# A change to a kernel

A Trainium2 kernel in raw Bass. Each change is traced through the code before it is run; then its result is given, and at the end why.

## The inputs

From the reference program:

~~~python
kernel_name = 'mk_seq_preln_d2_jaxref_r8_4b84d8'
~~~

The reference program's inputs, by name, type and shape:

~~~text
L0_attn_in_features: float32 [16, 256, 128]
L0_attn_Wq: float32 [128, 128]
L0_attn_Wk: float32 [128, 128]
L0_attn_Wv: float32 [128, 128]
L0_attn_Wo: float32 [128, 128]
L0_ffn_router_w: float32 [128, 8]
L0_ffn_router_b: float32 [8]
L0_ffn_w1: float32 [8, 128, 512]
L0_ffn_b1: float32 [8, 512]
L0_ffn_w2: float32 [8, 512, 128]
L0_ffn_b2: float32 [8, 128]
L1_attn_wq: float32 [64, 128]
L1_attn_wk: float32 [64, 128]
L1_attn_wv: float32 [64, 128]
L1_attn_wo: float32 [128, 64]
L1_ffn_w_gate: float32 [128, 8]
L1_ffn_b_gate: float32 [8]
L1_ffn_W1: float32 [8, 128, 512]
L1_ffn_b1: float32 [8, 512]
L1_ffn_W2: float32 [8, 512, 128]
L1_ffn_b2: float32 [8, 128]
~~~

## The kernel

This version passes the check below. Parts that the changes do not touch are left out, as marked.

~~~python
import concourse.bass as bass
from concourse import mybir
from concourse.alu_op_type import AluOpType as ALU
from contextlib import ExitStack
F32 = mybir.dt.float32
BF16 = mybir.dt.bfloat16
I32 = mybir.dt.int32
ACT = mybir.ActivationFunctionType
AX = mybir.AxisListType
P = 128
NSEQ, S, D = 16, 256, 128
TPS = S // P
NT = NSEQ * TPS
H, DH = 16, 8
# ... lines 15 to 17 left out
E = 8
ROUTED = ((0, 6), (6, 8), (14, 8))
LATE = 22
HANDED = 4
YRING = 8
KS = NPART * NPART * DH
KM = KS + NPART
MASKED = -1e30
def counts(value):
    return not isinstance(value, int) or value > 0
def value(eng, v):
    return v if isinstance(v, int) else eng.to_reg(v)
def load_pack(nc, sp, t, dram, w):
    sp.dma_start(t["wpack0"][:, :, 0:PK], dram[f"wpack{w}"]).then_inc(t["packs_loaded"], 16)
    sp.dma_start(t["wpack0"][:, :, PK:PK + D], dram[f"b2r{w}"].unsqueeze(0).to_broadcast([P, E, D])).then_inc(t["packs_loaded"], 16)
def head_of(u, j):
    return 8 * (u // 2) + 2 * j + u % 2
def scatter_rows(nc, t, scattered, k, i):
    nc.gpsimd.indirect_dma_start(out=t["queue0"], out_offset=bass.IndirectOffsetOnAxis(ap=t["rseats"][:, k, i:i + 1], axis=0),
                                 in_=t["rxr"][:, i, k, :], in_offset=None).then_inc(scattered, 16)
def causal_attention(nc, t, dram, scratch):
    NU = 12
    NB = 4
    LEAD = 3
    EARLY = LEAD * TPS
    WR, LD = 1, NPART + NPART * NPART
    x, mean, rstd = t["x"], t["mean"], t["rstd"]
    with ExitStack() as ctx:
        def sb(name, shape, dt):
            return ctx.enter_context(nc.sbuf_tensor(name, shape, dt))
        def sem(name):
            return ctx.enter_context(nc.semaphore(name))
# ... lines 50 to 56 stand in the diff
        mres = sb("mres", [P, TPS, H], F32)
        mpad = sb("mpad", [P, TPS, P], BF16)
        mparts = mpad[:, :, 0:NPART * H].rearrange("p s (a h) -> p s a h", h=H)
        mT = sb("mT", [NPART * H, S], BF16)
        pT = [sb(f"pT{u}", [P, 3 * 512], F32) for u in range(NQ)]
        oT = [sb(f"oT{i}", [P, NQ // 2, S], F32) for i in range(2)]
        rcp = sb("rcp", [P, TPS, H], F32)
        on = sb("on", [P, TPS, D], F32)
        turn = sb("turn", [P, NQ], F32)
        onT = sb("onT", [D, S], F32)
        rxr, rseats, top, filled, cst = t["rxr"], t["rseats"], t["top"], t["filled"], t["cst"]
        rxrT = [sb(f"rxrT{i}", [D, 512], F32) for i in range(2)]
        rlg, rcand, rl2, rcmax = sb("rlg", [P, 8, E], F32), sb("rcand", [P, 8, E], F32), sb("rl2", [P, 8, E], F32), sb("rcmax", [P, 8], F32)
        rpick, rplace, rposf = sb("rpick", [P, 17, E], BF16), sb("rplace", [P, 16, E], F32), sb("rposf", [P, 16], F32)
        qst, kst, vaug = t["qst"], t["kst"], t["vaug"]
        ident, identb = t["ident"], t["identb"]
        max_ps = ctx.enter_context(nc.psum_tensor("max_ps", [P, 2, 512], F32))
        sc_ps = ctx.enter_context(nc.psum_tensor("sc_ps", [P, 3, 512], F32))
        av_ps = ctx.enter_context(nc.psum_tensor("av_ps", [P, 512], F32))
        mix_ps = ctx.enter_context(nc.psum_tensor("mix_ps", [P, 2, 512], F32))
        xn_ready, xnT_done, xnT_ready = sem("xn_ready"), sem("xnT_done"), sem("xnT_ready")
        qk_done, part1_ready, resid_ready = sem("qk_done"), sem("part1_ready"), sem("resid_ready")
        part2_ready, parts_ready = sem("part2_ready"), sem("parts_ready")
        parts_stored = [sem(f"parts_stored{i}") for i in range(2)]
        stack_loaded = [sem(f"stack_loaded{i}") for i in range(NB)]
        def transfers(c, r, n, k):
            return (c + (n - r)) * (k * 16 // n)
        unit_done, unit_reduced = sem("unit_done"), sem("unit_reduced")
        msplit, mparts_ready = sem("msplit"), sem("mparts_ready")
        mT_done, mT_ready, mrows_loaded = sem("mT_done"), sem("mT_ready"), sem("mrows_loaded")
        v_done, v_ready = sem("v_done"), sem("v_ready")
        scores_done, probs_ready, probs_causal, av_done, oT_ready = sem("scores_done"), sem("probs_ready"), sem("probs_causal"), sem("av_done"), sem("oT_ready")
        o_done, rcp_ready, on_ready = sem("o_done"), sem("rcp_ready"), sem("on_ready")
        onT_done, onT_ready, out_done, x_added = sem("onT_done"), sem("onT_ready"), sem("out_done"), sem("x_added")
        stats_done = sem("stats_done")
# ... lines 92 to 98 stand in the diff
        r_lg_done, r_lg_read, r_picked, r_ranked = sem("r_lg_done"), sem("r_lg_read"), sem("r_picked"), sem("r_ranked")
        r_rank_read, r_seated, scattered = sem("r_rank_read"), sem("r_seated"), t["scattered"]
        def stage(b):
            return (b // 4 - 1, "ABCD"[b % 4]) if b >= 4 else (-1, "")
        def half(g, h):
            first, n = ROUTED[g]
            return (first, 4) if h == 0 else (first + 4, n - 4)
        def bank_of(c):
            return 1 - c % 2 if isinstance(c, int) and c < LEAD else 1
        def v_bank(c):
            return 0 if isinstance(c, int) and c == 0 else 1
        def unit_heads(k):
            return (0, 4 * k, 4) if k < 4 else (1, 2 * (k - 4), 2)
        block = ctx.enter_context(nc.Block(no_gpsimd_drain=True))
        def stack_free(eng, c, r, shifted):
            stored, read = transfers(c, r % 2, 2, WR), NQ * (c - 3)
            eng.wait_ge(parts_stored[r % 2], stored)
            if counts(shifted):
                eng.wait_ge(mrows_loaded, shifted * 16)
            if counts(read):
                eng.wait_ge(scores_done, read)
        def load_keys(eng, c, r):
            for i in range(NPART):
                rows = slice(NPART * i * DH, NPART * (i + 1) * DH)
                eng.dma_start(kst[r][rows, :, :], scratch[r % 2][1].rearrange("a d h s -> (a d) (h s)")).then_inc(stack_loaded[r], 16)
        def load_queries(eng, c, r):
            for i in range(NPART):
                for a in range(NPART):
                    rows = slice((NPART * i + a) * DH, (NPART * i + a + 1) * DH)
                    eng.dma_start(qst[r][rows, :, :], scratch[r % 2][0, i].rearrange("d h s -> d (h s)")).then_inc(stack_loaded[r], 16)
        def run(eng, body, prologue, tail):
            prologue()
            for b in range(NSEQ):
                body(b, b % NB, s1=b + LEAD < NSEQ, s2=b + 1 < NSEQ, s4=b > 0)
            tail(NSEQ - 1, (NSEQ - 1) % NB)
        @block.tensor
        def _(pe):
            def transpose_x(c, r, normed):
                pe.wait_ge(xn_ready, c + 1)
                if counts(normed):
                    pe.wait_ge(on_ready, normed * 2)
                if isinstance(c, int) and c == 0:
                    pe.wait_ge(ident_ready, 2)
                before = c - 1 if isinstance(c, int) and c < LEAD else c
                if counts(before):
                    pe.wait_ge(resid_ready, before)
                for s in range(TPS):
                    last = nc.tensor.transpose(mix_ps[:, bank_of(c), s * P:(s + 1) * P], xn[:, s, :], ident[:])
                last.then_inc(xnT_done, 1)
            def turn_rows(b, g, h, pair):
                first, n = half(g, h)
                i = first + 2 * pair
                if 2 * pair >= n:
                    return
                bank = 1 - pair
                pe.wait_ge(r_xr_ready, i + 2)
# ... lines 155 to 160 stand in the diff
            def turned(b):
                g, at = stage(b)
                return sum(half(g, at == "C")) // 2 if at in ("B", "C") else 0
            def logits(b, g, h):
                first, n = half(g, h)
                pe.wait_ge(r_xrT_ready, turned(b))
                pe.wait_ge(consts_loaded, 16 * 10)
                for k in range(n):
                    last = nc.tensor.matmul(mix_ps[:, 0, k * E:(k + 1) * E], rxrT[h][:, k * P:(k + 1) * P], t["wr0"][:],
                                            start=True, stop=True)
                last.then_inc(r_lg_done, 1)
            def rank(g):
                J = 2 * ROUTED[g][1]
                pe.wait_ge(r_picked, g + 1)
                out = mix_ps[:, 0, 0:(J + 1) * E].rearrange("p (j e) -> p j e", e=E)
                nc.tensor.matmul(out.rearrange("p j e -> p (j e)"), t["before"][:], rpick[:, 0:J + 1, :].rearrange("p j e -> p (j e)"),
                                 start=True, stop=False, skip_group_check=True)
                for j in range(J):
                    last = nc.tensor.matmul(out[:, j + 1:J + 1, :], t["onesb"][:],
                                            rpick[:, j:j + 1, :].to_broadcast([P, J - j, E]), start=False, stop=(j == J - 1),
                                            skip_group_check=True)
                last.then_inc(r_ranked, 1)
            def project_qk(c, r):
                g, at = stage(c - LEAD)
                if at in ("B", "C"):
                    pe.wait_ge(r_xrT_ready, half(g, at == "C")[0] // 2 + 1)
                pe.wait_ge(xnT_ready, c + 1)
                if isinstance(c, int) and c == 0:
                    pe.wait_ge(wqk_loaded, 32)
                nc.tensor.matmul(mix_ps[:, bank_of(c), 0:S], t["wq0"][:], xnT[r][:], start=True, stop=True)
                nc.tensor.matmul(mix_ps[:, bank_of(c), S:2 * S], t["wk0"][:], xnT[r][:], start=True, stop=True).then_inc(qk_done, 1)
            def project_v(c, r, normed, projected):
                if turned(c - 1):
                    pe.wait_ge(r_xrT_ready, turned(c - 1))
                pe.wait_ge(xnT_ready, c + 1)
# ... lines 196 to 246 left out
            def values(c, r, u):
                if u == 0:
                    pe.wait_ge(v_ready, 2 * (c + 1))
                pe.wait_ge(probs_causal, c * NQ + u + 1)
                if u == 0 and counts(c):
                    pe.wait_ge(oT_ready, c)
                col = (u // 2) * S
                for j in range(4):
                    nc.tensor.matmul(av_ps[32 * j:32 * j + 32, col:col + S], vaug[r % 2][:, 0, head_of(u, j), :], pT[u][:, j * S:(j + 1) * S],
                                     start=(u % 2 == 0), stop=False, tile_position=(0, 32 * j), skip_group_check=True)
                for j in range(4):
                    last = nc.tensor.matmul(av_ps[32 * j:32 * j + 32, col + P:col + S], vaug[r % 2][:, 1, head_of(u, j), :],
                                            pT[u][:, 4 * S + j * P:4 * S + (j + 1) * P], start=False, stop=(u % 2 == 1),
                                            tile_position=(0, 32 * j), skip_group_check=True)
                last.then_inc(av_done, 1)
# ... lines 262 to 270 left out
            def t_v(c):
                return c + 2 if not isinstance(c, int) else min(c + 2, NSEQ)
            def transpose_on(c):
                pe.wait_ge(on_ready, 2 * (c + 1))
                for s in range(TPS):
                    last = nc.tensor.transpose(mix_ps[:, 0, s * P:(s + 1) * P], on[:, s, :], ident[:])
                last.then_inc(onT_done, 1)
            def project_out(c):
                if turned(c + 1):
                    pe.wait_ge(r_xrT_ready, turned(c + 1))
                pe.wait_ge(onT_ready, c + 1)
                for s in range(TPS):
                    last = nc.tensor.matmul(mix_ps[:, 0, S + s * P:S + (s + 1) * P], onT[:, s * P:(s + 1) * P],
                                            t["wo0"][:], start=True, stop=True)
                last.then_inc(out_done, 1)
            def prologue():
                transpose_x(0, 0, 0)
                transpose_x(1, 1, 0)
                project_qk(0, 0)
                project_qk(1, 1)
                transpose_x(2, 2, 0)
                project_qk(2, 2)
                project_v(0, 0, 0, 2)
                pe.wait_ge(ident_ready, 3)
                for k in range(NU):
                    unit(0, 0, k)
                transpose_max(0)
            def body(b, r, s1=True, s2=True, s4=True):
                before, after, later = (r - 1) % NB, (r + 1) % NB, (r + LEAD) % NB
                projected = b + LEAD + 1 if s1 else NSEQ
                g, at = stage(b)
                def next_units(*ks):
                    if s2:
# ... lines 304 to 329 stand in the diff
                if s1:
# ... lines 331 to 338 stand in the diff
                if s4:
                    project_out(b - 1)
                if at == "B":
                    logits(b, g, 0)
                if at == "C":
                    logits(b, g, 1)
# ... lines 345 to 355 stand in the diff
            run(pe, body, prologue, tail)
        @block.scalar
        def _(act):
            def copy_xT(c, r):
                act.wait_ge(xnT_done, c + 1)
                if counts(c - NB + 1):
                    act.wait_ge(v_done, c - NB + 1)
# ... lines 363 to 368 stand in the diff
                    act.wait_ge(parts_stored[r % 2], transfers(c - 2, r % 2, 2, WR))
                nc.scalar.copy(parts[r % 2][:, :, 0, :], mix_ps[:, bank_of(c), :].rearrange("p (w s) -> p w s", w=2)).then_inc(part1_ready, 1)
            def copy_mT(c, r):
                act.wait_ge(mT_done, c + 1)
                if counts(c * 16):
                    act.wait_ge(mrows_loaded, c * 16)
                nc.scalar.copy(mT[:], max_ps[:, 0, :].bitcast(BF16)[0:NPART * H, 0:S]).then_inc(mT_ready, 1)
            def exp(c, u):
                act.wait_ge(scores_done, c * NQ + u + 1)
                if counts((c - 1) * NQ + u + 1):
                    act.wait_ge(av_done, (c - 1) * NQ + u + 1)
                nc.scalar.activation(pT[u][:], sc_ps[:].rearrange("p a s -> p (a s)"), ACT.Exp,
                                     scale=float(DH) ** -0.5).then_inc(probs_ready, 1)
            def take_oT(c, r):
                act.wait_ge(av_done, NQ * (c + 1))
                nc.scalar.copy(oT[r % 2][:].rearrange("p u s -> p (u s)"), av_ps[:]).then_inc(oT_ready, 1)
            def copy_onT(c):
                act.wait_ge(onT_done, c + 1)
                if counts(c):
                    act.wait_ge(out_done, c)
                nc.scalar.copy(onT[:], mix_ps[:, 0, 0:S]).then_inc(onT_ready, 1)
            def route_deviations(g):
                first, n = ROUTED[g]
                act.wait_ge(r_var_ready, g + 1)
                nc.scalar.activation(ntmp[:, 4, first:first + n], ntmp[:, 3, first:first + n], ACT.Sqrt, bias=t["eps"][:]).then_inc(r_std_ready, 1)
                nc.scalar.activation(idle[:], t["eps"][:], ACT.Exp)
            def take_rows(g, h, pair):
                first, n = half(g, h)
                i = first + 2 * pair
                if 2 * pair >= n:
                    return
                act.wait_ge(r_xrT_done, i // 2 + 1)
# ... lines 401 to 408 left out
                act.wait_ge(v_done, c + 1)
                if counts(NQ * (c - 1)):
                    act.wait_ge(av_done, NQ * (c - 1))
                pairs = vaug[r % 2][:].rearrange("p s (g i) w -> p (s g) i w", i=2)
                for i in range(2):
                    nc.scalar.copy(pairs[:, :, i, (DH + 1) * i:(DH + 1) * i + DH],
                                   mix_ps[:, v_bank(c), 0:S].rearrange("p (g i d) -> p g i d", i=2, d=DH)[:, :, i, :]).then_inc(v_ready, 1)
            def standard_deviations(n, tiles):
                act.wait_ge(var_ready, n)
                nc.scalar.activation(ntmp[:, 4, tiles], ntmp[:, 3, tiles], ACT.Sqrt, bias=t["eps"][:]).then_inc(std_ready, 1)
            def prologue():
                act.wait_ge(eps_ready, 1)
                nc.scalar.activation(idle[:], t["eps"][:], ACT.Sqrt)
                act.wait_ge(ones_ready, 1)
                for c in range(NB):
                    act.dma_start(kst[c][KS:KM, :, :].rearrange("a h s -> a (h s)").rearrange("a (n k) -> a n k", k=P),
                                  ones_row[:].unsqueeze(1).to_broadcast([NPART, H * S // P, P])).then_inc(ones_loaded, 16)
                standard_deviations(1, slice(0, EARLY))
                copy_xT(0, 0)
                copy_xT(1, 1)
                first_part(0, 0)
                first_part(1, 1)
                copy_xT(2, 2)
                stack_free(act, 0, 0, 0)
                load_queries(act, 0, 0)
                act.wait_ge(vaug_ready, 6)
                take_v(0, 0)
                first_part(2, 2)
                standard_deviations(2, slice(EARLY, NT))
                copy_mT(0, 0)
            def body(b, r, s1=True, s2=True, s4=True):
# ... lines 440 to 460 stand in the diff
                if at == "C":
                    take_rows(g, 1, 1)
                if s1:
                    first_part(b + LEAD, (r + LEAD) % NB)
                exp(b, 2)
                exp(b, 3)
                if s2:
                    take_v(b + 1, (r + 1) % NB)
                    copy_mT(b + 1, (r + 1) % NB)
            def tail(b, r):
                take_oT(b, r)
                copy_onT(b)
            run(act, body, prologue, tail)
        @block.vector
        def _(dve):
            def token_stats(first, end, closes):
                for i in range(first, end):
                    last = nc.vector.bn_stats(stats[:, i, :], x[:, i, :])
                if closes:
                    last.then_inc(scaling, 1)
            def scales(n, first, end):
                ts = slice(first, end)
                me, m2e, mo, m2o = stats[:, ts, 1], stats[:, ts, 2], stats[:, ts, 4], stats[:, ts, 5]
                dve.wait_ge(scaling, 4 * n - 3)
                nc.vector.tensor_tensor(mean[:, ts], me, mo, ALU.add)
                nc.vector.tensor_tensor(ntmp[:, 0, ts], me, mo, ALU.subtract)
                nc.vector.tensor_tensor(ntmp[:, 1, ts], m2e, m2o, ALU.add).then_inc(scaling, 1)
                dve.wait_ge(scaling, 4 * n - 2)
                nc.vector.tensor_scalar(mean[:, ts], mean[:, ts], 0.5, None, ALU.mult)
                nc.vector.scalar_tensor_tensor(out=ntmp[:, 2, ts], in0=ntmp[:, 0, ts], scalar=0.25, in1=ntmp[:, 0, ts],
                                               op0=ALU.mult, op1=ALU.mult).then_inc(scaling, 1)
                dve.wait_ge(scaling, 4 * n - 1)
                nc.vector.scalar_tensor_tensor(out=ntmp[:, 3, ts], in0=ntmp[:, 1, ts], scalar=1.0 / D, in1=ntmp[:, 2, ts],
                                               op0=ALU.mult, op1=ALU.add).then_inc(var_ready, 1)
                dve.wait_ge(std_ready, n)
                nc.vector.reciprocal(rstd[:, ts], ntmp[:, 4, ts]).then_inc(scaling, 1)
                dve.wait_ge(scaling, 4 * n)
            def normalise(c):
                if counts(c):
                    dve.wait_ge(xnT_done, c)
                for s in range(TPS):
                    i = c * TPS + s
                    last = nc.vector.tensor_scalar(xn[:, s, :], x[:, bass.ds(i, 1), :].rearrange("p a d -> p (a d)"),
                                                   mean[:, bass.ds(i, 1)], rstd[:, bass.ds(i, 1)], ALU.subtract, ALU.mult)
                last.then_inc(xn_ready, 1)
# ... lines 506 to 561 left out
            def route_scales(g):
# ... lines 563 to 566 left out
                dve.wait_ge(xn_ready, (first + n) // TPS)
                nc.vector.tensor_tensor(mean[:, ts], me, mo, ALU.add)
                nc.vector.tensor_tensor(ntmp[:, 0, ts], me, mo, ALU.subtract)
                link(nc.vector.tensor_tensor(ntmp[:, 1, ts], m2e, m2o, ALU.add))
                nc.vector.tensor_scalar(mean[:, ts], mean[:, ts], 0.5, None, ALU.mult)
# ... lines 572 to 575 left out
            def route_inverse(g):
                first, n = ROUTED[g]
                dve.wait_ge(r_std_ready, g + 1)
                link(nc.vector.reciprocal(rstd[:, first:first + n], ntmp[:, 4, first:first + n]))
            def route_rows(g, lo, hi):
                first, n = ROUTED[g]
                for i in range(first + lo, first + min(hi, n)):
                    nc.vector.tensor_scalar(rxr[:, i, 0, 0:D], x[:, i, :], mean[:, i:i + 1], rstd[:, i:i + 1],
# ... lines 584 to 627 left out
                link(nc.vector.tensor_tensor(rplace[:, 0:J, :], rplace[:, 0:J, :], rpick[:, 0:J, :], ALU.mult))
                link(nc.vector.reduce_sum(rposf[:, 0:J], rplace[:, 0:J, :], axis=AX.X))
                nc.vector.tensor_copy(rseats[:, :, first:first + n], rposf[:, 0:J].rearrange("p (k t) -> p k t", k=2)).then_inc(r_seated, 1)
                dve.wait_ge(r_seated, g + 1)
            def take_constants():
                dve.wait_ge(consts_loaded, 16 * 10)
                nc.vector.tensor_copy(t["before"][:], t["tri"][:, 0:P])
                nc.vector.tensor_copy(t["onesb"][:], t["tri"][:, P:2 * P])
                nc.vector.tensor_copy(rxr[:, :, :, D:D + 1].bitcast(I32).rearrange("p t k a -> p t (k a)"), t["ids"][:])
                nc.vector.memset(rpick[:], 0.0)
                o = E + NTHR + n_tiles(2)
                link(nc.vector.tensor_copy(filled[:], cst[:, o:o + E]))
            def prologue():
                nc.vector.memset(t["eps"][:], EPS).then_inc(eps_ready, 1)
                nc.vector.memset(mpad[:], 0.0)
                for va in vaug:
                    nc.vector.memset(va[:], 0.0).then_inc(vaug_ready, 1)
                dve.wait_ge(vaug_ready, 2)
                for va in vaug:
                    for i in range(2):
                        nc.vector.memset(va[:].rearrange("p s (g i) w -> p (s g) i w", i=2)[:, :, i, (DH + 1) * i + DH:(DH + 1) * i + DH + 1], 1.0).then_inc(vaug_ready, 1)
                dve.wait_ge(x_early, 16)
                token_stats(0, EARLY, 1)
                scales(1, 0, EARLY)
                normalise(0)
                normalise(1)
                residual(0, 0)
                normalise(2)
                residual(1, 1)
                dve.wait_ge(x_rest, 16)
                token_stats(EARLY, (EARLY + NT) // 2, 0)
# ... lines 659 to 664 stand in the diff
                for k in range(NU):
                    reduce_unit(0, k)
                split_max(0)
            def body(b, r, s1=True, s2=True, s4=True):
                def next_units(*ks):
                    if s2:
                        for k in ks:
                            reduce_unit(b + 1, k)
                g, at = stage(b)
                if b == 1:
# ... lines 675 to 682 stand in the diff
                next_units(2, 3, 4, 5)
                if at == "A" and g:
                    seat(g - 1)
                if at == "D":
                    first_top(g)
                next_units(6)
                if at == "A":
                    route_inverse(g)
                    route_rows(g, 0, 1)
                if at == "B":
                    route_rows(g, 4, 6)
                if at == "D":
                    first_pick(g)
                next_units(7)
                if s1:
                    residual(b + LEAD, (r + LEAD) % NB)
                if at == "A":
                    route_rows(g, 1, 2)
                if at == "D":
                    second_top(g)
                next_units(8)
                if at == "A":
                    route_rows(g, 2, 4)
                if at == "B":
                    route_rows(g, 6, 8)
                if at == "D":
                    second_pick(g)
                next_units(9, 10, 11)
                if s2:
                    split_max(b + 1)
                if at == "B":
                    take_logits(g, 0)
                if at == "C":
                    take_logits(g, 1)
                if b == NSEQ - 1:
# ... lines 718 to 722 left out
                if s4:
# ... lines 724 to 730 left out
        def _(pool):
# ... lines 732 to 753 left out
            def prologue():
# ... lines 755 to 764 left out
                for c in range(LEAD):
                    other_parts(c, c)
            def body(b, r, s1=True, s2=True, s4=True):
# ... lines 768 to 775 left out
                if s1:
                    other_parts(b + LEAD, (r + LEAD) % NB)
                drop_future(b, 3)
                if at in ("A", "B", "C") and g:
# ... lines 780 to 786 left out
        def _(sp):
# ... lines 788 to 803 left out
            def prologue():
                xv = dram["x"].rearrange("(t p) d -> p t d", p=P)
                sp.dma_start(x[:, 0:EARLY, :], xv[:, 0:EARLY, :]).then_inc(x_early, 16)
                for name in ("wq0", "wk0"):
                    sp.dma_start(t[name][:], dram[name]).then_inc(wqk_loaded, 16)
                sp.dma_start(x[:, EARLY:NT, :], xv[:, EARLY:NT, :]).then_inc(x_rest, 16)
# ... lines 810 to 824 left out
            def body(b, r, s1=True, s2=True, s4=True):
                if s1:
                    store_parts(b + LEAD, (r + LEAD) % NB)
                if s2:
                    load_rows(b + 1, (r + 1) % NB)
                if b == NSEQ - 2:
                    sp.wait_ge(scores_done, NQ * b)
                    load_pack(nc, sp, t, dram, 0)
                if s1:
                    load_stack(b + LEAD, (r + LEAD) % NB, b + 2)
# ... lines 835 to 837 left out
CAP = NT * P
# ... lines 839 to 843 left out
def n_tiles(slots):
    return 2 * (((slots * NT * P - E) // RT + E + 1) // 2)
# ... lines 846 to 949 left out
def experts(nc, t, dram, ys):
    GT = NT - LATE
# ... lines 952 to 955 left out
    SLOTS = NSEQ + 4
    ts = slice(LATE, NT)
    pads, tidx, ident, wpack = t["pads"], t["tidx"], t["ident"], t["wpack0"]
    queue = (t["queue0"], t["queue1"])
    x, mean, rstd, stats, ntmp, top, filled, cst = (t[n] for n in ("x", "mean", "rstd", "stats", "ntmp", "top", "filled", "cst"))
# ... lines 961 to 964 left out
    with ExitStack() as ctx:
        def sb(name, shape, dt=F32):
            return ctx.enter_context(nc.sbuf_tensor(f"{name}_e", shape, dt))
        def ring(name, shape, n=2, dt=F32):
            return [sb(f"{name}{i}", shape, dt) for i in range(n)]
        def ps(name, shape):
            return ctx.enter_context(nc.psum_tensor(f"{name}_e", shape, F32))
        def sem(name):
            return ctx.enter_context(nc.semaphore(f"{name}_e"))
# ... lines 974 to 976 left out
        back = sb("back", [P, 2, LATE, D])
        flat = back[:].rearrange("p k t d -> p (k t d)")
        xrT = [flat[:, h * 4 * P:(h + 1) * 4 * P] for h in range(3)]
        lg1, cand1, l2 = (sb(n, [P, GT, E]) for n in ("lg1", "cand1", "l2"))
        cmax1, pick1 = sb("cmax1", [P, GT]), sb("pick1", [P, J + 1, E], BF16)
        place1, posf1, gtmp = sb("place1", [P, J, E]), sb("posf1", [P, J]), sb("gtmp", [P, 3, NT])
        AT, B, BT, centre, wrc = sb("AT", [D, D]), sb("B", [D, WL]), sb("BT", [D, D]), sb("centre", [D, D]), sb("wrc", [D, E])
        xn, xnT = ring("xn", [P, TPS, D]), ring("xnT", [D, S])
        g_sb, t1, m_sb = ring("g", [D, D]), ring("t1", [D, D]), ring("m", [D, WL + E])
        shift, turn = sb("shift", [P, NT]), sb("turn", [P, 2 * len(LATER) + 1])
        terms, lg, gexp, gsum = sb("terms", [P, NT, 2 * E]), sb("lg", [P, NT, E]), sb("gexp", [P, 8, E]), sb("gsum", [P, 8])
        cand, cmax = sb("cand", [P, 8, E]), sb("cmax", [P, 8])
        pick, place, posf = sb("pick", [P, 9, E], BF16), sb("place", [P, 8, E]), sb("posf", [P, 8])
# ... lines 990 to 996 left out
        xt_loaded = [sem(f"xt_loaded{i}") for i in range(XRING)]
        y_stored = t["y_stored"]
        xT_done, xT_ready, w_ready, go_ready, biased = sem("xT_done"), sem("xT_ready"), sem("w_ready"), sem("go_ready"), sem("biased")
        h_done, hT_ready, y_done, y_ready, step = sem("h_done"), sem("hT_ready"), sem("y_done"), sem("y_ready"), sem("step")
        var1_ready, std1_ready = sem("var1_ready"), sem("std1_ready")
        xr1_ready, both_ready, xrT_done, xrT_ready = sem("xr1_ready"), sem("both_ready"), sem("xrT_done"), sem("xrT_ready")
        lg1_done, picked1, ranked1, seated1, gate1_exp = sem("lg1_done"), sem("picked1"), sem("ranked1"), sem("seated1"), sem("gate1_exp")
        weighed, added, combined = sem("weighed"), sem("added"), sem("combined")
        var_ready, std_ready, shift_ready = sem("var_ready"), sem("std_ready"), sem("shift_ready")
        centre_ready, ab_done, ab_ready = sem("centre_ready"), sem("ab_done"), sem("ab_ready")
        xn_ready, g_done, xg_ready, t1_done, t1_ready = sem("xn_ready"), sem("g_done"), sem("xg_ready"), sem("t1_done"), sem("t1_ready")
        m_done, m_ready, o_done, x_added = sem("m_done"), sem("m_ready"), sem("o_done"), sem("x_added")
        xr_ready, picked, ranked, seated = sem("xr_ready"), sem("picked"), sem("ranked"), sem("seated")
        gate_in, gate_exp, gated = sem("gate_in"), sem("gate_exp"), sem("gated")
# ... lines 1011 to 1041 left out
        def _(pool):
            last_place = [pool.to_reg(2 * NT * P - 1), pool.to_reg(NT * P - 1)]
# ... lines 1044 to 1097 left out
        def _(sp):
# ... lines 1099 to 1133 left out
            def load_back(c):
                first, n = PIECES[c]
                if c == FIRST_PIECES:
                    sp.wait_ge(combined, NT - LATE)
# ... lines 1138 to 1161 left out
        def _(dve):
# ... lines 1163 to 1194 left out
            def late_scales():
                me, m2e, mo, m2o = (stats[:, ts, k] for k in (1, 2, 4, 5))
                nc.vector.tensor_tensor(mean[:, ts], me, mo, ALU.add)
                nc.vector.tensor_tensor(ntmp[:, 0, ts], me, mo, ALU.subtract)
                link(nc.vector.tensor_tensor(ntmp[:, 1, ts], m2e, m2o, ALU.add))
                nc.vector.tensor_scalar(mean[:, ts], mean[:, ts], 0.5, None, ALU.mult)
# ... lines 1201 to 1204 left out
            def late_rows():
                dve.wait_ge(std1_ready, 1)
                link(nc.vector.reciprocal(rstd[:, ts], ntmp[:, 4, ts]))
                for i in range(LATE, NT):
                    nc.vector.tensor_scalar(rxr[:, i, 0, 0:D], x[:, i, :], mean[:, i:i + 1], rstd[:, i:i + 1],
# ... lines 1210 to 1248 left out
            def scales(first, n):
                tt = slice(first, first + n)
                me, m2e, mo, m2o = stats[:, tt, 1], stats[:, tt, 2], stats[:, tt, 4], stats[:, tt, 5]
                nc.vector.tensor_tensor(mean[:, tt], me, mo, ALU.add)
                nc.vector.tensor_tensor(ntmp[:, 0, tt], me, mo, ALU.subtract)
                link(nc.vector.tensor_tensor(ntmp[:, 1, tt], m2e, m2o, ALU.add))
                nc.vector.tensor_scalar(mean[:, tt], mean[:, tt], 0.5, None, ALU.mult)
                link(nc.vector.scalar_tensor_tensor(out=ntmp[:, 2, tt], in0=ntmp[:, 0, tt], scalar=0.25, in1=ntmp[:, 0, tt],
                                                    op0=ALU.mult, op1=ALU.mult))
                nc.vector.scalar_tensor_tensor(out=ntmp[:, 3, tt], in0=ntmp[:, 1, tt], scalar=1.0 / D, in1=ntmp[:, 2, tt],
                                               op0=ALU.mult, op1=ALU.add).then_inc(var_ready, 1)
            def inverse(n, first, k):
                dve.wait_ge(std_ready, n + 1)
                link(nc.vector.reciprocal(rstd[:, first:first + k], ntmp[:, 4, first:first + k]))
            def normalise(i):
                if i >= 2:
                    dve.wait_ge(g_done, i - 1)
                for s in range(TPS):
                    j = i * TPS + s
                    last = nc.vector.tensor_scalar(xn[i % 2][:, s, :], x[:, j, :], mean[:, j:j + 1], rstd[:, j:j + 1], ALU.subtract, ALU.mult)
                last.then_inc(xn_ready, 1)
# ... lines 1270 to 1281 left out
            def choose(g):
# ... lines 1283 to 1285 left out
                nc.vector.scalar_tensor_tensor(out=shift[:, tt], in0=mean[:, tt], scalar=-1.0, in1=rstd[:, tt],
                                               op0=ALU.mult, op1=ALU.mult).then_inc(shift_ready, 1)
                link(nc.vector.tensor_tensor(src, src, over_e(rstd[:, tt]), ALU.mult))
# ... lines 1289 to 1317 left out
            def slot(i):
# ... lines 1319 to 1321 left out
                if i + 1 < NSEQ:
                    normalise(i + 1)
# ... lines 1324 to 1332 left out
                if 0 <= i - 1 < NSEQ:
                    last = add_x(i - 1)
                    if i in routed:
                        link(last)
                        dve.wait_ge(xn_ready, i)
# ... lines 1338 to 1343 left out
            def first_work(i):
# ... lines 1345 to 1375 left out
                if i == SLOT - 1:
                    combine_rows(2)
                    inverse(0, 0, TPS * SCALED[0][1])
                    normalise(0)
# ... lines 1380 to 1427 left out
        def _(act):
# ... lines 1429 to 1433 left out
            def relu(i):
# ... lines 1435 to 1437 left out
                for s in range(2):
                    act.wait_ge(h_done, i * 2 + s + 1)
                    for c in range(FC):
                        last = nc.scalar.activation(hT[i % 2][:, s, c, :], h_ps[h_bank(i)][:, s, c * RT:(c + 1) * RT],
                                                    ACT.Relu, bias=wb[i % 4][:, s, FF + c:FF + c + 1])
# ... lines 1443 to 1452 left out
            def take_products():
                act.wait_ge(ab_done, 1)
                nc.scalar.copy(AT[:], l_ps[:, 0:D])
                nc.scalar.mul(B[:, 0:D], l_ps[:, D:2 * D], (3.0 / DL) ** 0.5)
# ... lines 1457 to 1460 left out
            def take_router():
                act.wait_ge(ab_done, 2)
                nc.scalar.copy(B[:, D:WL], l_ps[:, 3 * D + E:3 * D + 2 * E]).then_inc(ab_ready, 1)
# ... lines 1464 to 1467 left out
            def deviations(n, first, k):
                act.wait_ge(var_ready, n + 1)
                nc.scalar.activation(ntmp[:, 4, first:first + k], ntmp[:, 3, first:first + k], ACT.Sqrt, bias=t["eps"][:]).then_inc(std_ready, 1)
# ... lines 1471 to 1486 left out
            def route_rows(h):
                g, first, n = halves[h]
                act.wait_ge(shift_ready, g + 1)
                for j in range(first, first + n):
                    nc.scalar.activation(rxr[:, j, 0, 0:D], rxr[:, j, 1, 0:D], ACT.Identity, bias=shift[:, j:j + 1], scale=rstd[:, j:j + 1]).then_inc(xr_ready, 1)
# ... lines 1492 to 1496 left out
            def slot(i):
                if i < NSEQ:
                    take_xg(i)
                if 0 <= i - 1 < NSEQ:
# ... lines 1501 to 1507 left out
                if i < NSEQ:
# ... lines 1509 to 1521 left out
            nc.scalar.activation(ntmp[:, 4, ts], ntmp[:, 3, ts], ACT.Sqrt, bias=t["eps"][:]).then_inc(std1_ready, 1)
# ... lines 1523 to 1561 left out
        def _(pe):
# ... lines 1563 to 1592 left out
            def turn_rows(h):
                first, n = CUTS[h]
                pe.wait_ge(xr1_ready, first + n)
                if h:
                    pe.wait_ge(xrT_ready, h)
                for k in range(n):
                    last = nc.tensor.transpose(l_ps[:, k * P:(k + 1) * P], rxr[:, LATE + first + k, 0, 0:D], ident[:])
                last.then_inc(xrT_done, 1)
# ... lines 1601 to 1607 left out
            def rank_late():
                pe.wait_ge(picked1, 1)
                nc.tensor.matmul(ranks1.rearrange("p j e -> p (j e)"), t["before"][:], pick1[:].rearrange("p j e -> p (j e)"),
# ... lines 1611 to 1626 left out
            def turn(i):
                pe.wait_ge(xn_ready, i + 1)
# ... lines 1629 to 1632 left out
                for s in range(TPS):
                    nc.tensor.transpose(x_ps[:, s * P:(s + 1) * P], xn[i % 2][:, s, :], ident[:])
                for s in range(TPS):
                    last = nc.tensor.matmul(g_ps, xn[i % 2][:, s, :], xn[i % 2][:, s, :], start=(s == 0), stop=(s == TPS - 1))
# ... lines 1637 to 1640 left out
            def second_product(i):
# ... lines 1642 to 1646 left out
                nc.tensor.matmul(m_ps, t1[i % 2][:], B[:], start=True, stop=True).then_inc(m_done, 1)
# ... lines 1648 to 1654 left out
            def rank(g):
# ... lines 1656 to 1662 left out
                nc.tensor.matmul(out.rearrange("p j e -> p (j e)"), t["before"][:], pick[:, 0:n + 1, :].rearrange("p j e -> p (j e)"),
# ... lines 1664 to 1668 left out
            def slot_begin(i):
                if i < NSEQ:
                    turn(i)
                if 0 <= i - 1 < NSEQ:
                    second_product(i - 1)
            def slot_end(i):
                if i < NSEQ:
                    first_product(i)
                if 0 <= i - 1 < NSEQ:
# ... lines 1678 to 1681 left out
            for i in range(NI1 + 1):
# ... lines 1683 to 1696 left out
                if i == 0:
                    turn_rows(0)
                    turn_rows(1)
                if i == 1:
                    turn_rows(2)
# ... lines 1702 to 1723 left out
def program(nc, dram):
    ys = nc.dram_tensor("expert_rows", (2 * NT * P, D), F32).ap()
    scratch = [nc.dram_tensor(f"parts_scratch{i}", (2, NPART, DH, H, S), BF16).ap() for i in range(2)]
    with ExitStack() as ctx:
# ... lines 1728 to 1736 left out
        alloc(ctx, ("x", [P, NT, D], F32), ("stats", [P, NT, 6], F32), ("mean", [P, NT], F32), ("rstd", [P, NT], F32),
              ("ntmp", [P, 5, NT], F32), ("eps", [P, 1], F32), ("ident", [P, P], F32), ("identb", [P, P], BF16),
              ("wr0", [D, E], F32), ("br0", [P, E], F32), ("wr1", [D, E], F32), ("br1", [P, E], F32),
              ("cst", [P, NCST], F32), ("ids", [P, NT, 2], I32), ("tri", [P, 2 * P], F32), ("before", [P, P], BF16), ("onesb", [P, P], BF16),
              ("wq1", [DL, D], F32), ("wkv1", [DL, 2 * D], F32), ("wo1", [DL, D], F32),
              ("gates", [P, 2, NT], F32), ("pads", [P, 2 * NIT], I32), ("tidx", [P, 2, 2 * NIT], I32), ("tails", [P, E], I32), ("nothing", [P, 2 * (D + 1)], F32),
              ("rxr", [P, NT, 2, D + 1], F32), ("rseats", [P, 2, NT], mybir.dt.uint32), ("top", [P, 2, NT], F32), ("filled", [P, E], F32), ("wpack0", [P, E, PK + D], F32))
# ... lines 1744 to 1755 left out
def kernel(**inputs):
# ... lines 1757 to 1774 left out
    arrays = {
        "x": lay(x.reshape(NT * P, D)),
# ... lines 1777 to 1786 left out
        "ids": lay(_np.arange(2)[None, None, :] * (NT * P) + _np.arange(NT)[None, :, None] * P + _np.arange(P)[:, None, None]).astype(_np.int32),
# ... lines 1788 to 1790 left out
    dram["out"] = nc.dram_tensor("out_x", (NT * P, D), F32, kind="ExternalOutput").ap()
# ... lines 1792 to 1794 left out
~~~

## The check

Each version is built for the chip and then run in the instruction-level simulator with its race detector on. The run must end, and the outputs must be finite and agree with the reference within bounds. A version can fail by a data race, a semaphore race, a deadlock, NaN or inf, wrong values, a read of memory that it has not written, or a refusal by the build. The simulator fills memory that was never written with NaN and refuses most reads of bytes that still belong to an earlier tile.

## Change 1, to the kernel above

~~~diff
--- before.py
+++ after.py
@@ -50,7 +50,7 @@
         xn = sb("xn", [P, TPS, D], F32)
         xnT = [sb(f"xnT{i}", [D, S], F32) for i in range(NB)]
         parts = [sb(f"parts{i}", [P, 2, NPART, S], BF16) for i in range(2)]
-        idle = sb("idle", [P, 1], F32)
+        idle, offset = sb("idle", [P, 1], F32), sb("offset", [P, NT], F32)
         resid = sb("resid", [P, 2, S], F32)
         ones_row = sb("ones_row", [NPART, P], BF16)
         mx = sb("mx", [P, TPS, H], F32)
@@ -92,7 +92,7 @@
         x_early, x_rest, wqk_loaded, wvo_loaded, consts_loaded = sem("x_early"), sem("x_rest"), sem("wqk_loaded"), sem("wvo_loaded"), sem("consts_loaded")
         blank, ident_ready, ones_ready, vaug_ready, eps_ready = sem("blank"), sem("ident_ready"), sem("ones_ready"), sem("vaug_ready"), sem("eps_ready")
         ones_loaded = sem("ones_loaded")
-        scaling, var_ready, std_ready = sem("scaling"), sem("var_ready"), sem("std_ready")
+        scaling, var_ready, std_ready, offset_ready = sem("scaling"), sem("var_ready"), sem("std_ready"), sem("offset_ready")
         stats, ntmp = t["stats"], t["ntmp"]
         r_step, r_var_ready, r_std_ready, r_xr_ready = sem("r_step"), sem("r_var_ready"), sem("r_std_ready"), sem("r_xr_ready")
         r_xrT_done, r_xrT_ready, r_both_ready = sem("r_xrT_done"), sem("r_xrT_ready"), sem("r_both_ready")
@@ -155,6 +155,9 @@
                 pe.wait_ge(on_ready, 2 * b)
                 if bank == 1:
                     pe.wait_ge(resid_ready, min(b + LEAD, NSEQ))
+                    pe.wait_ge(xnT_ready, min(b + LEAD + 1, NSEQ))
+                else:
+                    pe.wait_ge(onT_ready, b)
                 for k in range(2):
                     last = nc.tensor.transpose(mix_ps[:, bank, S + k * P:S + (k + 1) * P], rxr[:, i + k, 0, 0:D], ident[:])
                 last.then_inc(r_xrT_done, 1)
@@ -304,26 +307,23 @@
                         for k in ks:
                             unit(b + 1, after, k)
                 if s4:
-                    values(b - 1, before, 3)
                     transpose_max(b)
                 next_units(0, 1)
                 if s4:
                     transpose_o(b - 1, before)
                 next_units(2, 3)
+                if s1:
+                    transpose_x(b + LEAD, later, b)
+                if s4:
+                    transpose_on(b - 1)
                 scores(b, r, 0)
                 next_units(4)
                 if at == "B":
                     turn_rows(b, g, 0, 0)
+                    turn_rows(b, g, 0, 1)
                 if at == "C":
                     turn_rows(b, g, 1, 0)
-                if s1:
-                    transpose_x(b + LEAD, later, b)
-                if at == "B":
-                    turn_rows(b, g, 0, 1)
-                if at == "C":
                     turn_rows(b, g, 1, 1)
-                if s4:
-                    transpose_on(b - 1)
                 next_units(5)
                 scores(b, r, 1)
                 next_units(6)
@@ -331,8 +331,8 @@
                     project_qk(b + LEAD, later)
                 next_units(7)
                 scores(b, r, 2)
+                next_units(8)
                 values(b, r, 0)
-                next_units(8)
                 values(b, r, 1)
                 scores(b, r, 3)
                 next_units(9, 10)
@@ -345,11 +345,11 @@
                 if at == "D":
                     rank(g)
                 next_units(11)
-                values(b, r, 2)
                 if s2:
                     project_v(b + 1, after, b, projected)
+                values(b, r, 2)
+                values(b, r, 3)
             def tail(b, r):
-                values(b, r, 3)
                 transpose_o(b, r)
                 transpose_on(b)
                 project_out(b)
@@ -363,6 +363,13 @@
                 if counts(c - NB + 1):
                     act.wait_ge(qk_done, c - NB + 1)
                 nc.scalar.copy(xnT[r][:], mix_ps[:, bank_of(c), 0:S]).then_inc(xnT_ready, 1)
+            def normalise(c):
+                act.wait_ge(offset_ready, 1)
+                act.wait_ge(xnT_done, c)
+                for s in range(TPS):
+                    i = c * TPS + s
+                    last = nc.scalar.activation(xn[:, s, :], x[:, i, :], ACT.Identity, bias=offset[:, i:i + 1], scale=rstd[:, i:i + 1])
+                last.then_inc(xn_ready, 1)
             def first_part(c, r):
                 act.wait_ge(qk_done, c + 1)
                 if counts(c - 1):
@@ -440,21 +447,23 @@
                 g, at = stage(b)
                 if s4:
                     take_oT(b - 1, (r - 1) % NB)
+                if s1:
+                    normalise(b + LEAD)
                 if at == "A":
                     route_deviations(g)
                 if at == "B":
                     second_rows(g, 0)
                 if at == "C":
                     second_rows(g, 1)
-                exp(b, 0)
                 if s1:
                     copy_xT(b + LEAD, (r + LEAD) % NB)
+                if s4:
+                    copy_onT(b - 1)
+                exp(b, 0)
                 if at == "B":
                     take_rows(g, 0, 0)
                 if at == "C":
                     take_rows(g, 1, 0)
-                if s4:
-                    copy_onT(b - 1)
                 exp(b, 1)
                 if at == "B":
                     take_rows(g, 0, 1)
@@ -659,6 +668,8 @@
                 residual(2, 2)
                 token_stats((EARLY + NT) // 2, NT, 1)
                 scales(2, EARLY, NT)
+                nc.vector.scalar_tensor_tensor(out=offset[:, EARLY:NT], in0=mean[:, EARLY:NT], scalar=-1.0, in1=rstd[:, EARLY:NT],
+                                               op0=ALU.mult, op1=ALU.mult).then_inc(offset_ready, 1)
                 nc.vector.memset(t["nothing"][:], 0.0)
                 nc.vector.memset(t["pads"][:], 0.0)
                 nc.vector.memset(t["tables"][-1][:], 0.0)
@@ -675,8 +686,6 @@
                     take_constants()
                 if at == "A":
                     route_scales(g)
-                if s1:
-                    normalise(b + LEAD)
                 next_units(0, 1)
                 if s4:
                     normalise_o(b - 1)
~~~

### Trace

1. The hunks, in order.
 - `offset` [P, NT] F32 is added in SBUF.
 - Semaphore `offset_ready` is added.
 - `turn_rows` gains waits: `xnT_ready` for bank 1, `onT_ready` for bank 0.
 - PE body: `transpose_x` (mix_ps bank 1) and `transpose_on` (bank 0) move ahead of `scores(b, r, 0)` and both `turn_rows`; `values(b-1, before, 3)` goes.
 - `values(b, r, 0)` moves after unit 8.
 - `project_v` precedes `values(b, r, 2)`, and `values(b, r, 3)` joins the body and leaves the tail.
 - ACT gains `normalise`, writing `xn` from `x`, `offset`, `rstd`.
 - ACT body: `normalise(b + LEAD)` is added; `copy_xT` and `copy_onT` precede `exp(b, 0)`.
 - The DVE prologue writes `offset[:, EARLY:NT]`.
 - The DVE body loses `normalise(b + LEAD)`.

2. Space and legality. `offset` adds 128 bytes per partition, a small growth. The new activation takes SBUF tiles [P, 128] and two [P, 1] fp32 operands; the Trainium skill's ScalarE page gives `func(scale * in + bias)` with per-partition pointers. With offset = -mean·rstd the result is (x-mean)·rstd up to rounding. Identity is among the filler functions of every table set. Legal.

3. Who writes `offset`? The first ACT use is c = 3, tiles 6 and 7; the last is c = 15, tiles 30 and 31. EARLY = 6, so 6:32 covers them. The DVE instruction follows `dve.wait_ge(scaling, 4 * n)`, which covers the reciprocal just before it. `mean` was finished by the earlier scaling waits. Its completion increments `offset_ready`, and ACT waits for 1, so `rstd` and the x_rest load, both waited on by DVE earlier, are ordered too.

4. Is `xn` overwritten too soon? DVE still writes it for c = 0, 1, 2. ACT at b = 0 waits `xnT_done >= 3`, meaning `transpose_x(2)` has read it, and that transpose waited `xn_ready >= 3`. At b = 6, c = 9 waits for 9, with `transpose_x(8)` in PE body 5. At b = 12, c = 15 waits for 15. `xn_ready` changes its incrementing engine only after reaching 3, so wait c+1 has one way to be met.

5. Do later writes to `rstd` race with ACT's reads? `route_scales(g)` waits `xn_ready >= (first + n)//TPS`: 3, 7, 11 at b = 4, 8, 12. Those are exactly the sequences owning tiles 0..5, 6..13, 14..21. `rstd` is rewritten in `route_inverse` afterwards on DVE. At b = 8 ACT may be reading tiles 22 and 23 (c = 11), which are disjoint. At b = 12 it reads 30 and 31. `offset` is a separate buffer, never rewritten. This closes on the `xn_ready` wait, now a cross-engine one.

6. The removed DVE `normalise` carried `dve.wait_ge(xnT_done, c)`. Could `normalise_o` have needed it for `on`? Even the old wait, for `transpose_x(b+2)`, did not cover `transpose_on(b-2)`, which came later in PE body b-1. That read lies ahead of `transpose_o(b-1)`, on whose result `normalise_o(b-1)` acts; the skill's PSUM page has matmuls complete in program order. Nothing is lost there.

7. `transpose_x(b+3)` earlier in bank 1. It waits `xn_ready` b+4, `on_ready` 2b and `resid_ready` b+3. The normalised output of b-1 and the residual of b+2 are therefore finished. At b = 0 it needs `resid_ready` 3, given by prologue `residual(2, 2)`. The increment's internals are left out, but the wait itself is unchanged.

8. `transpose_on(b-1)` earlier in bank 0, columns 0:256. Could ranks in columns 0:136, or logits, still be unread at b = 8? It waits `on_ready >= 16`, from `normalise_o(7)`, after units 0 and 1 on DVE. `take_logits` is at the end of an earlier DVE body. The lines that read the ranks are left out; `seat(g-1)` stands after units 2..5. In the old order `transpose_on` stood before unit 5 on PE, so no PE wait ahead of it could depend on a read behind unit 5's reduction without a deadlock. The passing code must read the ranks before `on_ready` 16, and that wait still stands.

9. Bank conflicts with `turn_rows`. At b = 5, `transpose_x(8)` lands in bank 1 and ACT copies it. The first pair, also bank 1, now waits `xnT_ready >= min(9, 16)`, copy 8 complete. The second pair, bank 0, waits `onT_ready >= 5`, `copy_onT(4)` complete. At b = 13 the first wait is 16, supplied by `copy_xT(15)` at b = 12. At b = 6, g = 0, the second pair has n = 2 and returns. Afterwards `project_qk` and `project_out` wait on `r_xrT_ready`, so ACT's `take_rows` is clear of both banks' next writes.

10. Deadlock, PE against ACT, at b = 5. ACT needs `av_done` 20 for `take_oT(4)`, supplied by PE's previous body, which now ends in `values(4, 3)`. ACT then normalises 8. PE goes through units 0..3 and `transpose_o(4)` (served by `take_oT`), then `transpose_x(8)` and `transpose_on(4)` (served by DVE's `normalise_o`, after units 0 and 1). ACT does `copy_xT(8)` and `copy_onT(4)`; the latter wants `out_done >= 4`, from PE body 4. PE has issued `scores(5, 0)` before `turn_rows`, so ACT's `exp(5, 0)` needs nothing later. `take_rows` pair 0, `exp(5, 1)`, then pair 1: PE issues both pairs before scores 1, and the second needs only `copy_onT`, which precedes all of these. No cycle.

11. At an A stage, b = 8, ACT waits in `route_deviations` before `copy_xT`. DVE's `route_scales` is at its body start and wants `xn_ready >= 7`, long met. DVE needs no `copy_xT` of this body for it. Closed.

12. `values` order. u runs 0, 1, 2, 3 in each body, once for each of 16 sequences, so `av_done` reaches 64. The start at u = 2 clears bank bits after columns 0:S have finished accumulation. `exp(c, u)` waits for the previous sequence's same u. `values(b, 3)` needs `exp(b, 3)`, ahead of `take_v(b+1)` on ACT, and pool's `drop_future(b, 3)`; neither needs a later PE instruction. `copy_mT(b+1)` needs the next body's `transpose_max`, but all PE needs for `values(b, 3)` precedes that copy.

13. `project_v(b+1)` before `values(b, 2)`: `take_v(b+1)` writes `vaug[(b+1)%2]` after `av_done >= 4b`, while values of b read the other buffer. At b = 15, s2 is false and only the values run. The tail then waits for 64, already supplied.

14. `copy_xT(b+3)` overwrites xnT of b-1; it keeps `v_done >= b` and `qk_done >= b`. `x` tiles of c are altered only after c's own output product, long after ACT's read.

15. No fault is found. The riskiest access is ACT's read of `rstd` beside DVE's routing rewrite, closed by `dve.wait_ge(xn_ready, (first + n) // TPS)`; next is the earlier bank 0 transpose, closed by `on_ready`. The remaining doubt is in omitted waits. The forecast is a pass.

Verdict before the run: it passes the check (chance of passing: 82 in 100).

### Result

The version passed the check.

## Why change 1 passed

A near version failed with a data race:

~~~text
PsumBankConflict: PSUM bank conflict (core 0): Activation READ(mix_ps) and the earlier PE WRITE(mix_ps) both use PSUM bank 7, partitions 0-31, and nothing orders them: the earlier instruction is PE instruction #713 and engine Activation is only synchronized with PE instructions through #708.
Prior Instruction I-995 :  PE Matmult out=[dt.float32@mix_ps_set+896:[[1024, 128], [1, 128]]] in=[dt.float32@ident_set:[[128, 128], [1, 128]], dt.float32@rxr_set+258:[[8256, 128], [1, 128]]] start_tensor_calc=True stop_tensor_calc=True is_transpose=True tile_size=(128, 128) tile_position=(0, 0)  update:S[r_xrT_done]++1
[cut]
~~~

From that version to this one:

~~~diff
--- before.py
+++ after.py
@@ -156,4 +156,7 @@
                 if bank == 1:
                     pe.wait_ge(resid_ready, min(b + LEAD, NSEQ))
+                    pe.wait_ge(xnT_ready, min(b + LEAD + 1, NSEQ))
+                else:
+                    pe.wait_ge(onT_ready, b)
                 for k in range(2):
                     last = nc.tensor.transpose(mix_ps[:, bank, S + k * P:S + (k + 1) * P], rxr[:, i + k, 0, 0:D], ident[:])
@@ -453,13 +456,13 @@
                 if at == "C":
                     second_rows(g, 1)
-                exp(b, 0)
                 if s1:
                     copy_xT(b + LEAD, (r + LEAD) % NB)
+                if s4:
+                    copy_onT(b - 1)
+                exp(b, 0)
                 if at == "B":
                     take_rows(g, 0, 0)
                 if at == "C":
                     take_rows(g, 1, 0)
-                if s4:
-                    copy_onT(b - 1)
                 exp(b, 1)
                 if at == "B":
~~~

The easiest break is in `turn_rows`. PE now issues `transpose_x(b + LEAD)` and `transpose_on(b - 1)` before both pairs, so ACT may still be reading either result when PE writes columns 256:512 of the same bank.

The near version shows this. Its prior write, `mix_ps_set+896` from `rxr_set+258`, is column 384 of `mix_ps` bank 1 and tile 1: the k = 1 transpose of pair 0 at b = 5. The ACT read is likely `copy_xT(8)`, which waits only for the transpose before that write. The added `pe.wait_ge(xnT_ready, min(b + LEAD + 1, NSEQ))` asks for 9 there, so the copy is over. For pair 1, `pe.wait_ge(onT_ready, b)` does the same in bank 0 for `copy_onT(4)`; its fault alone was not run.

The kernel before the change issued pair 0 before `transpose_x`, and pair 1 before `transpose_on`, so the following copies waited for transposes issued after those writes.

Moving both copies before `exp(b, 0)` likely only shortens the new waits: in the old ACT order `copy_onT` needs pair 0, which PE issues before waiting for pair 1.

The rule comes from the message and the Trainium skill's PSUM page: accesses by two engines to one bank and quadrant must be ordered, even at disjoint columns.

On a chip. No chip run of this version is shown, and a pass in the simulator leaves that open.

The trace in hindsight. The forecast was right. Step 9 decided it: waits of 9 and 5 at b = 5, and 16 at b = 13, recount correctly. Step 8 has a false number: "ranks in columns 0:136 ... at b = 8". There g - 1 = 0, J = 12 and (J + 1) * E = 104; 136 belongs to b = 12. Its close rests on left-out rank reads and on the older kernel having passed. Step 6 rests on the unseen `normalise_o`, step 10 passes over `second_rows`, and step 14 rests on unseen writes to `x`. The result settles these doubts for the simulator only. Step 7 leaves out `take_v(b)`, which also reads bank 1; ACT issues it before the `normalise` whose completion supplies `xn_ready`.

To carry over. When transposes into a shared PSUM bank are moved ahead of another PE write to that bank, check that the later write waits for the copy out of the earlier result, or that the copy waits for the later write, even where the columns are disjoint.
